# A change to a kernel

A Trainium2 kernel in raw Bass. Each change is traced through the code before it is run; then its result is given, and at the end why.

## The inputs

From the reference program:

~~~python
kernel_name = 'mk_seq_preln_d1_jaxref_r4_e22d92'
~~~

The reference program's inputs, by name, type and shape:

~~~text
L0_attn_x: float32 [4, 2048, 256]
L0_attn_mask: int32 [4, 512]
L0_attn_Wq: float32 [256, 256]
L0_attn_bq: float32 [256]
L0_attn_Wk: float32 [256, 256]
L0_attn_bk: float32 [256]
L0_attn_Wv: float32 [256, 256]
L0_attn_bv: float32 [256]
L0_attn_Wo: float32 [256, 256]
L0_attn_bo: float32 [256]
L0_ffn_router_w: float32 [8, 256]
L0_ffn_w1: float32 [8, 512, 256]
L0_ffn_b1: float32 [8, 512]
L0_ffn_w2: float32 [8, 256, 512]
L0_ffn_b2: float32 [8, 256]
~~~

## The kernel

This version passes the check below. Parts that the changes do not touch are left out, as marked.

~~~python
import math
from contextlib import ExitStack
import concourse.bass as bass
from concourse import mybir
F32, F16, BF16 = mybir.dt.float32, mybir.dt.float16, mybir.dt.bfloat16
I32, U32 = mybir.dt.int32, mybir.dt.uint32
ACT = mybir.ActivationFunctionType
ALU = mybir.AluOpType
AX = mybir.AxisListType
P = 128
B, S, D = 4, 2048, 256
H, HD = 16, 16
E, F = 8, 512
T = B * S
C = 128
STEPS = S // C
KC = D // P
VC = HD + 1
HC = H // KC
PAIRS = H // 2
STACK = 3 * 2 * HD
FC = F // P
MT = 256
CAP = T + MT
NT = (2 * T + E * (MT - 1)) // MT
DUMMY = E * CAP
ROWS = DUMMY + E * MT
ROW = D + 4
TOKEN, PROB1, PROB2, FIRST = range(D, ROW)
WS = 16.0
QS = 0.5
EPS = 1e-5
DEN_EPS = 1e-6 * QS * QS
C_IDENT, C_IOTA8, C_CAPS, C_TRI8, C_TILES = 0, 128, 136, 144, 208
C_POW, C_LN, C_PAD, C_TOKEN, C_END = 280, 284, 285, 287, 287 + STEPS * B
H_TRI, H_ONES, H_END = 0, 128, 256
B_IDENT, B_MASK, B_BLOCK, B_END = 0, P, P + C, P + C + KC * HC * VC
def constants():
# ... lines 39 to 56 left out
    b[:, B_BLOCK:] = np.tile(np.repeat(p[:, None] // HD == np.arange(HC), VC, axis=1), (1, KC))
    return f, h, b
def build(nc, x, wqkvo, bqk, bv, bo, rw, w1, b1, w2, b2, cf, ch, cb, out):
    qk_dram = nc.dram_tensor("qk_parts", (2, 2, 4, P, B * C), F16, kind="Internal").ap()
    xg_dram = nc.dram_tensor("expert_in", (ROWS, ROW), F32, kind="Internal").ap()
    x_steps = x.rearrange("(b i p) d -> i p b d", b=B, p=C)
    out_steps = out[0:T].rearrange("(b i p) d -> i p b d", b=B, p=C)
    with ExitStack() as ctx:
        def sem(name):
            return ctx.enter_context(nc.semaphore(name))
        def sb(name, shape, dt, where=ctx):
            return where.enter_context(nc.sbuf_tensor(name, shape, dt))
        def ps(name):
            return ctx.enter_context(nc.psum_tensor(name, [P, 512], F32))
        w1s = sb("w1s", [P, 2, E * KC, F], F16)
        was = sb("was", [P, 2, 4, KC, D], F16)
# ... lines 73 to 107 left out
        xT = sb("xT", [P, 2, KC, B * C], F16, att)
# ... lines 109 to 115 left out
        aT = sb("aT", [P, 2, KC, C], F16, att)
# ... lines 117 to 156 left out
        pF = [ps("pF0"), ps("pF1")]
        pS = [ps("pS0"), ps("pS1")]
        pO = ps("pO")
        pA = ps("pA")
# ... lines 161 to 165 left out
        mask16 = cbs[:, B_MASK:B_MASK + C].unsqueeze(1).to_broadcast([P, 4, C])
        route_bank = lambda c, b: [pR, pS[0], pS[1], pF[0]][b] if c == STEPS + 1 else pR
        route_copy = lambda c, b: xn[:, b] if c == STEPS + 1 else xn2T[:, b % 2].rearrange("p k n -> p (k n)")
        score_bank = lambda front, n: (pS + pF)[n] if not front else pS[n % 2]
        LOGITS, POS = KC * C, KC * C + B * E
        consts_in = sem("consts_in")
        cf_in = sem("cf_in")
        CONSTS = 16 * 7
# ... lines 174 to 177 left out
        wsplit_lo = sem("wsplit_lo")
# ... lines 179 to 187 left out
        xn_done, xr_in, xr_done = sem("xn_done"), sem("xr_in"), sem("xr_done")
        xT_ps, xT_hi, xT_lo = sem("xT_ps"), sem("xT_hi"), sem("xT_lo")
        qk_ps, qk_neg, qk_lin, qk_f = sem("qk_ps"), sem("qk_neg"), sem("qk_lin"), sem("qk_f")
        qk_hi, qk_lo, qk_out = sem("qk_hi"), sem("qk_lo"), sem("qk_out")
        stack_in = [sem("stack_in0"), sem("stack_in1")]
# ... lines 193 to 196 left out
        u_ps, ut_done, state_new = sem("u_ps"), sem("ut_done"), sem("state_new")
        aT_ps, aT_hi, aT_lo, wo_ps = sem("aT_ps"), sem("aT_hi"), sem("aT_lo"), sem("wo_ps")
        x1_done, x1_out = sem("x1_done"), sem("x1_out")
        xn2_done, xn2T_ps, xn2T_done, lg_ps = sem("xn2_done"), sem("xn2T_ps"), sem("xn2T_done"), sem("lg_ps")
# ... lines 201 to 206 left out
        TAB = 14
        RT = 11
        def front_of(j, c):
            return 2 * j + c, j + c // 2
        LOOP0, LOOP1 = 5, 15
        END = STEPS + 3
        def iterations(engine, body):
            body(0, 0)
            body(0, 1, back=False)
            body(0, 1, front=False)
            for c in range(2, LOOP0):
                body(0, c)
            with engine.Fori(0, (LOOP1 - LOOP0) // 2) as j:
                for c in (LOOP0, LOOP0 + 1):
                    body(j, c)
            for c in range(LOOP1, END):
                body(0, c)
        def real(j, c):
            return not isinstance(j, int) or 0 <= c < STEPS
# ... lines 226 to 233 left out
        W2E = E // W2Q
        rows_T = [pR, pF[0]]
        hidden = [pS, [pO, pA]]
        y_bank = [pU, pF[1]]
        def tiles(engine, body, first=-2):
            for c in range(first, 2):
                body(0, c)
            with engine.Fori(0, (NT - 5) // 2) as j:
                for c in (2, 3):
                    body(j, c)
            for c in range(2 + (NT - 5) // 2 * 2, NT):
                body(0, c)
        def is_tile(j, c):
            return not isinstance(j, int) or 0 <= c < NT
        def feature_rows(m, par):
            return qf[:, par, m] if m < 2 else kf[:, m - 2]
        def carry_wait(engine):
            engine.sem_inc(passed[engine.engine], 1)
        block = ctx.enter_context(nc.Block())
        @block.sync
        def _(sp):
# ... lines 255 to 262 left out
            sp.dma_start(w1raw[:], w1[:, 0:F]).then_inc(w1_in, 16)
            def body(j, c, front=True, back=True):
                i, _ = front_of(j, c)
                r, _ = front_of(j, c - 2)
                fr, ro, nx = front and real(j, c), real(j, c - 2), front and real(j, c + 1)
                for n in range(0 if c == 1 else 2 if c == 0 else 1 if nx else 0):
                    sp.wait_ge(xn_done, 4 * (i + n) + 4)
                    sp.dma_start(xs[:], x_steps[bass.ds(i + n + 1, 1)].rearrange("i p b d -> p (i b) d")).then_inc(x_in, 16)
                if ro:
                    sp.wait_ge(x1_done, 4 * r + 4)
                    sp.dma_start(out_steps[bass.ds(r, 1)].rearrange("i p b d -> p (i b) d"), x1[:]).then_inc(x1_out, 16)
                if fr:
                    par = c % 2
                    sp.dma_start(xr[:, par], x_steps[bass.ds(i, 1)].rearrange("i p b d -> p (i b) d")).then_inc(xr_in, 16)
                    sp.wait_ge(qk_hi, 4 * i + 4)
                    sp.wait_ge(qk_lo, 4 * i + 4)
                    if c >= 2:
                        sp.wait_ge(stack_in[par], 144 * (j + c // 2))
                    sp.dma_start(qk_dram[par].rearrange("h m p n -> p (h m) n"),
                                 qkhl[:].rearrange("p h m n -> p (h m) n")).then_inc(qk_out, 16)
                    sp.wait_ge(qk_out, 16 * i + 16)
                    if c >= 2:
                        sp.wait_ge(sc_ps, 16 * (i - 1))
                    else:
                        sp.wait_ge(wsplit_lo, 4)
                        sp.wait_ge(qst_zero, 2)
                    rows = qk_dram[par].rearrange("h (t k) p n -> h t (k p) n", t=2)
                    for part in range(3):
                        src = rows[part // 2, 1].rearrange("(a r) n -> r a n", r=2 * HD)
                        sp.dma_start(kst[2 * HD * part:2 * HD * (part + 1), par], src).then_inc(stack_in[par], 16)
                        src = rows[part % 2, 0].rearrange("(a e d) n -> e d a n", e=2, d=HD)
                        for e in range(2):
                            r0 = 2 * HD * part + HD * e
                            sp.dma_start(qst[r0:r0 + HD, par, :, e], src[e]).then_inc(stack_in[par], 16)
                if fr and nx:
                    sp.wait_ge(w1_lo, i + 1)
                    sp.dma_start(w1raw[:], w1[:, bass.ds(i * F + F, F)]).then_inc(w1_in, 16)
                if c == 2:
                    sp.wait_ge(pads_set, 2)
                    for n in range(E):
                        sp.dma_start(xg_dram[DUMMY + n * MT:DUMMY + (n + 1) * MT].rearrange("(s p) d -> p s d", p=P),
                                     pads[:]).then_inc(pads_out, 16)
                    sp.dma_start(out[T:T + MT].rearrange("(s p) d -> p s d", p=P), pads[:, :, 0:D]).then_inc(pads_out, 16)
                if c == STEPS:
                    for n in range(W2Q):
                        sp.wait_ge(*((sc_ps, 16 * STEPS) if n < W2Q // 2 else (o_ps, 4 * STEPS)))
                        sp.dma_start(w2raw[:, n * W2E:(n + 1) * W2E].rearrange("p e f d -> p (e f d)"),
                                     w2[:, n * W2E * FC * D:(n + 1) * W2E * FC * D]).then_inc(w2_in[n], 16)
                    sp.wait_ge(u_ps, 4 * STEPS)
                    sp.dma_start(b2s[:].rearrange("p e d -> p (e d)"), b2.partition_broadcast(P)).then_inc(b2_in, 16)
            iterations(sp, body)
            sp.wait_ge(tail_done, 1)
            for e in range(E):
                row = sp.value_load(tails_i[0:1, e:e + 1], min_val=0, max_val=ROWS - MT)
                sp.dma_start(xg_dram[bass.ds(row, MT)].rearrange("(s p) d -> p s d", p=P), pads[:]).then_inc(tail_out, 16)
            sp.wait_ge(tab, TAB)
            def load(j, c):
                t, th = front_of(j, c)
                if not is_tile(j, c):
                    return
                row = sp.value_load(table[0:1, 0, bass.ds(t, 1)], min_val=0, max_val=ROWS - MT)
                if c == 0:
                    sp.wait_ge(tail_out, 16 * E)
                    sp.wait_ge(pads_out, 16 * (E + 1))
                    for n in range(2):
                        sp.wait_ge(scat_out[n], 128 * STEPS // 2)
                if c >= 2:
                    sp.wait_ge(gt_ps, t - 1)
                    sp.wait_ge(meta, t - 1)
                sp.dma_start(xg[:, c % 2], xg_dram[bass.ds(row, MT), :].rearrange("(s p) d -> p s d", p=P)).then_inc(xg_in[c % 2], 16)
            tiles(sp, load, 0)
        @block.tensor
        def _(pe):
            def split3(out, lhs, rhs, n, first=True):
                terms = [(a, b_, k) for a, b_ in ((0, 0), (0, 1), (1, 0)) for k in range(n)]
                for t, (a, b_, k) in enumerate(terms):
                    mm = nc.tensor.matmul(out, lhs(a, k), rhs(b_, k), start=(t == 0), stop=(t == len(terms) - 1))
                return mm
            def body(j, c, front=True, back=True):
                i, _ = front_of(j, c)
                s, _ = front_of(j, c - 1)
                r, _ = front_of(j, c - 2)
                q, _ = front_of(j, c - 3)
                fr, bk, ro, sc = front and real(j, c), back and real(j, c - 1), real(j, c - 2), real(j, c - 3)
                turn_k = front and real(j, c - 1)
                par, sp_ = c % 2, (c - 1) % 2
                first_s, first_r = c == 1, c == 2
                def x_transposes(k):
                    if k == 0:
                        pe.wait_ge(xn_done, 4 * i + 4)
                    if c >= 1:
                        pe.wait_ge(v_done, 2 * i - 1 + k)
                    for b in range(B):
                        mm = nc.tensor.transpose(pF[k][:, b * C:(b + 1) * C], xn[:, b, k * P:(k + 1) * P], ident)
                    mm.then_inc(xT_ps, 1)
                def project(m):
                    if m == 0:
                        pe.wait_ge(xT_lo, 2 * i + 2)
                    if m >= 2:
                        pe.wait_ge(qk_lin, 4 * i + m - 1)
                    w, k0 = m // 2, (m % 2) * P
                    if c == 0 and m % 2 == 0:
                        pe.wait_ge(wsplit_lo, w + 1)
                    split3(pF[m % 2][:], lambda a, k: was[:, a, w, k, k0:k0 + P], lambda a, k: xT[:, a, k], KC).then_inc(qk_ps, 1)
                def values(n):
                    pe.wait_ge(qk_lin, 4 * i + 3 + n)
                    if c == 0 and n == 0:
                        pe.wait_ge(wsplit_lo, 4)
                    for b in (2 * n, 2 * n + 1):
                        mm = split3(pF[n][:, (b % 2) * D:(b % 2 + 1) * D], lambda a, k: xT[:, a, k, b * C:(b + 1) * C],
                                    lambda a, k: was[:, a, 2, k], KC)
                    mm.then_inc(v_ps, 1)
                def k_rows(n):
                    if n == 0:
                        pe.wait_ge(qk_f, 4 * s + 4)
                        if not first_s:
                            pe.wait_ge(ut_done, 4 * s)
                    else:
                        pe.wait_ge(kn_done, 2 * s + 1)
                    for b in (2 * n, 2 * n + 1):
                        for k in range(KC):
                            c0 = (b % 2) * D + k * P
                            mm = nc.tensor.transpose(pU[:, c0:c0 + P], kf[:, k, b * C:(b + 1) * C], ident)
                    mm.then_inc(kn_ps, 1)
                def scores(b, n):
                    g = 16 * s + 4 * b + n
                    if b == n == 0:
                        pe.wait_ge(stack_in[sp_], 144 * (j + (c - 1) // 2 + 1))
                    if not fr and b == 0 and n >= 2:
                        pe.wait_ge(v_done, min(2 * (c + 1), 2 * STEPS))
                    elif not (first_s and 4 * b + n < 2):
                        pe.wait_ge(sc_lo, g - 1 if fr or b == 0 else g - 3)
                    o = score_bank(fr, n)
                    nc.tensor.matmul(o[:], ident16, mask16, start=True, stop=False, skip_group_check=True)
                    for e in range(2):
                        pr = 2 * n + e
                        mm = nc.tensor.matmul(o[:, e * 2 * C:(e + 1) * 2 * C], kst[0:STACK, sp_, pr, b * C:(b + 1) * C],
                                              qst[0:STACK, sp_, pr, :, b * C:(b + 1) * C], start=False, stop=(e == 1),
                                              skip_group_check=True)
                    mm.then_inc(sc_ps, 1)
                def attend(b):
                    g = 4 * s + b
                    if first_s:
                        pe.wait_ge(zero_set, 1)
                    else:
                        pe.wait_ge(state_new, 4 * s - 3 + b)
                    if not (first_s and b == 0):
                        pe.wait_ge(at_done, g)
                    for k in range(KC):
                        nc.tensor.matmul(pO[:, k * HC * VC:(k + 1) * HC * VC], qf[:, sp_, k, b * C:(b + 1) * C], state[:, b, k],
                                         start=(k == 0), stop=False, skip_group_check=True)
                    pe.wait_ge(sc_lo, 4 * g + 4)
                    pe.wait_ge(v_lo, s + 1)
                    for h in range(H):
                        for a, b_ in ((0, 0), (0, 1), (1, 0)):
                            mm = nc.tensor.matmul(pO[:, h * VC:(h + 1) * VC], ahl[:, b % 2, a, h * C:(h + 1) * C],
                                                  vhl[:, sp_, b_, b, h * VC:(h + 1) * VC], start=False,
                                                  stop=(h == H - 1 and a == 1), skip_group_check=True)
                    mm.then_inc(o_ps, 1)
                    pe.wait_ge(kn_done, 2 * s + 2)
                    if not (first_s and b == 0):
                        pe.wait_ge(ut_done, g)
                    for k in range(KC):
                        mm = nc.tensor.matmul(pU[:, k * HC * VC:(k + 1) * HC * VC], kn[:, b, k * P:(k + 1) * P],
                                              v[:, sp_, b, k * HC:(k + 1) * HC].rearrange("p h c -> p (h c)"), start=True, stop=True)
                    mm.then_inc(u_ps, 1)
                def out_transpose(s, b):
                    g = 4 * s + b
                    pe.wait_ge(at_done, g + 1)
                    for k in range(KC):
                        mm = nc.tensor.transpose(pA[:, k * C:(k + 1) * C], at[:, k * P:(k + 1) * P], ident)
                    mm.then_inc(aT_ps, 1)
                def out_project(s, b):
                    g = 4 * s + b
                    pe.wait_ge(aT_lo, g + 1)
                    if not (first_s and b == 0):
                        pe.wait_ge(x1_done, g)
                    split3(pA[:, D:2 * D], lambda a, k: aT[:, a, k], lambda a, k: was[:, a, 3, k], KC).then_inc(wo_ps, 1)
                def route_transpose(b):
                    g = 4 * r + b
                    pe.wait_ge(xn2_done, g + 1)
                    if b == 0 and not first_r:
                        pe.wait_ge(slot_done, r)
                    for k in range(KC):
                        mm = nc.tensor.transpose(route_bank(c, b)[:, k * C:(k + 1) * C], xn2[:, c % 2, b, k * P:(k + 1) * P], ident)
                    mm.then_inc(xn2T_ps, 1)
                def route_logits(b):
                    g = 4 * r + b
                    pe.wait_ge(xn2T_done, g + 1)
                    for k in range(KC):
                        mm = nc.tensor.matmul(pR[:, LOGITS + b * E:LOGITS + (b + 1) * E],
                                              route_copy(c, b)[:, k * C:(k + 1) * C], rws[:, k],
                                              start=(k == 0), stop=(k == KC - 1))
                    mm.then_inc(lg_ps, 1)
                def route_positions():
                    pe.wait_ge(cnt_done, q + 1)
                    if c != 3:
                        pe.wait_ge(carry_done, q)
                    else:
                        pe.wait_ge(zero_set, 2)
                    o = pR[:, POS:POS + B * E]
                    nc.tensor.matmul(o, chs[:, H_TRI:H_TRI + P], cnt[:].rearrange("p b e -> p (b e)"), start=True, stop=False,
                                     skip_group_check=True)
                    for d in range(1, B):
                        nc.tensor.matmul(o[:, d * E:], chs[:, H_ONES:H_ONES + P],
                                         cnt[:, 0:B - d].rearrange("p b e -> p (b e)"), start=False, stop=False,
                                         skip_group_check=True)
                    nc.tensor.matmul(o, chs[:, H_ONES:H_ONES + P], carry[:].unsqueeze(1).to_broadcast([P, B, E]), start=False,
                                     stop=True, skip_group_check=True).then_inc(pos_ps, 1)
                if fr:
                    x_transposes(0)
                    x_transposes(1)
                if bk:
                    scores(0, 0)
                if ro:
                    out_transpose(r, 3)
                if bk:
                    scores(0, 1)
                if turn_k:
                    k_rows(0)
# ... lines 483 to 493 left out
                if bk:
                    scores(0, 2)
                if ro:
                    out_project(r, 3)
                if fr:
                    project(1)
                if bk:
                    scores(0, 3)
                if turn_k:
                    k_rows(1)
                if bk:
                    scores(1, 0)
                if fr:
                    project(2)
                if bk:
                    attend(0)
                    scores(1, 1)
                if fr:
                    project(3)
                if bk:
                    out_transpose(s, 0)
                    scores(1, 2)
                if ro:
                    route_transpose(0)
                if bk:
                    scores(1, 3)
                    out_project(s, 0)
                if ro:
                    route_logits(0)
                    route_transpose(1)
                if bk:
                    scores(2, 0)
                    attend(1)
                    scores(2, 1)
                if ro:
                    route_logits(1)
                    route_transpose(2)
                if fr:
                    values(0)
                if bk:
                    out_transpose(s, 1)
                    scores(2, 2)
                if ro:
                    route_logits(2)
                    route_transpose(3)
                if bk:
                    scores(2, 3)
                    out_project(s, 1)
                    scores(3, 0)
                    scores(3, 1)
                    attend(2)
                if ro:
                    route_logits(3)
                if bk:
                    scores(3, 2)
                    out_transpose(s, 2)
                    scores(3, 3)
                if fr:
                    values(1)
                if bk:
                    out_project(s, 2)
                    attend(3)
            pe.wait_ge(cf_in, 16)
            pe.wait_ge(consts_in, CONSTS)
            iterations(pe, body)
            pe.wait_ge(carry_done, STEPS)
            pe.wait_ge(slot_done, STEPS)
            nc.tensor.matmul(pR[:, 0:E], chs[:, H_ONES:H_ONES + P], carry[:], start=True, stop=True).then_inc(tot_ps, 1)
            def tile(j, c):
                t, th = front_of(j, c)
                def hidden_layer():
                    p1 = (c + 1) % 2
                    e = pe.value_load(table[0:1, 1, bass.ds(t + 1, 1)], min_val=0, max_val=E - 1)
                    pe.wait_ge(gt_lo, t + 2)
                    if c == -1:
                        pe.wait_ge(w1_lo, E * KC)
                    if c + 1 >= 2:
                        pe.wait_ge(gelu, 4 * t)
                    for f in range(FC):
                        mm = split3(hidden[p1][f // 2][:, (f % 2) * MT:(f % 2 + 1) * MT],
                                    lambda a, k: w1s[:, a, bass.ds(e * KC + k, 1), f * P:(f + 1) * P].rearrange("p e f -> p (e f)"),
                                    lambda a, k: gT[:, p1, a, k * MT:(k + 1) * MT], KC)
                        if f % 2:
                            mm.then_inc(h_ps, 1)
                def turn():
                    pe.wait_ge(xg_in[c % 2], 16 * (j + (c + 2) // 2 + 1))
                    if c + 2 >= 2:
                        pe.wait_ge(gt_lo, t + 1)
                    for k in range(KC):
                        for s in range(MT // P):
                            mm = nc.tensor.transpose(rows_T[c % 2][:, k * MT + s * P:k * MT + (s + 1) * P],
                                                     xg[:, c % 2, s, k * P:(k + 1) * P], ident)
                    mm.then_inc(gt_ps, 1)
                def second_layer():
                    e = pe.value_load(table[0:1, 1, bass.ds(t, 1)], min_val=0, max_val=E - 1)
                    pe.wait_ge(g_lo, t + 1)
                    if c == 0:
                        pe.wait_ge(w2_lo, W2Q)
                    if c >= 2:
                        pe.wait_ge(y_done, t - 1)
                    for s in range(MT // P):
                        mm = split3(y_bank[c % 2][:, s * D:(s + 1) * D], lambda a, f: ghl[:, c % 2, a, f, s * P:(s + 1) * P],
                                    lambda a, f: w2s[:, a, bass.ds(e, 1), f].rearrange("p e d -> p (e d)"), FC)
                    mm.then_inc(y_ps, 1)
                if c == -1:
# ... lines 599 to 610 left out
        def _(act):
            raw = kst[:].bitcast(F32).rearrange("p a b c -> p (a b c)")[:, 0:4 * KC * D]
            act.dma_start(cbs[:], cb).then_inc(consts_in, 16)
            act.dma_start(raw.rearrange("p (w n) -> p w n", w=4 * KC),
                          wqkvo.rearrange("w (k p) n -> p (w k) n", p=P)).then_inc(raw_in, 16)
            def normalise(i, half, first=False):
                if half == 0:
                    act.wait_ge(x_in, 16 * i + 16)
                    act.wait_ge(ln1_sh, i + 1)
                    if not first:
                        act.wait_ge(xT_ps, 2 * i)
                for b in (2 * half, 2 * half + 1):
                    nc.scalar.activation(xn[:, b], xs[:, b], ACT.Identity, bias=sh1[:, b:b + 1], scale=rs1[:, b:b + 1]).then_inc(xn_done, 1)
            for half in range(2):
                normalise(0, half, first=True)
            act.wait_ge(raw_in, 16)
            for w in range(4):
                nc.scalar.activation(was[:, 0, w], raw.rearrange("p (w k n) -> p w k n", w=4, k=KC)[:, w], ACT.Copy,
                                     scale=WS).then_inc(wsplit_hi, 1)
            act.wait_ge(cf_in, 16)
            act.wait_ge(consts_in, CONSTS)
            def body(j, c, front=True, back=True):
# ... lines 633 to 639 left out
                def kn_rows(n):
                    act.wait_ge(kn_ps, 2 * s + 1 + n)
                    if c >= 2:
                        act.wait_ge(u_ps, 4 * s)
                    nc.scalar.activation(kn[:, 2 * n:2 * n + 2].rearrange("p b d -> p (b d)"), pU[:], ACT.Copy).then_inc(kn_done, 1)
                def score_hi(b, n):
                    g = 16 * s + 4 * b + n
                    act.wait_ge(sc_ps, g + 1)
                    if n == 0 and not (c == 1 and b < 2):
                        act.wait_ge(o_ps, 4 * s + b - 1)
                    nc.scalar.activation(ahl[:, b % 2, 0, n * 4 * C:(n + 1) * 4 * C], score_bank(fr, n)[:], ACT.Relu).then_inc(sc_hi, 1)
                def x_hi(k):
                    act.wait_ge(xT_ps, 2 * i + k + 1)
                    if c >= 1:
                        act.wait_ge(v_ps, 2 * i)
                    nc.scalar.activation(xT[:, 0, k], pF[k][:], ACT.Copy).then_inc(xT_hi, 1)
                def feature_in(m):
                    act.wait_ge(qk_ps, 4 * i + m + 1)
                    if not (c == 0 and m < 2):
                        act.wait_ge(qk_f, 4 * i + m - 1)
                    e_, l_ = et[:, m % 2], lt[:, m % 2]
                    nc.scalar.activation(e_, pF[m % 2][:], ACT.Relu, bias=negb[:, m:m + 1], scale=-1.0 / WS).then_inc(qk_neg, 1)
                    nc.scalar.activation(l_, pF[m % 2][:], ACT.Relu, bias=linb[:, m:m + 1], scale=QS / WS).then_inc(qk_lin, 1)
                def feature_exp(m):
                    e_ = et[:, m % 2]
                    act.wait_ge(qk_neg, 8 * i + 2 * m + 1)
                    nc.scalar.activation(e_, e_, ACT.Exp, bias=cfs[:, C_LN:C_LN + 1], scale=-1.0).then_inc(qk_neg, 1)
                def feature(m):
                    feature_in(m)
                    feature_exp(m)
                def qk_high(m):
                    act.wait_ge(qk_f, 4 * i + m + 1)
                    if c >= 1:
                        act.wait_ge(qk_out, 16 * i)
                    nc.scalar.activation(qkhl[:, 0, m], feature_rows(m, par), ACT.Copy).then_inc(qk_hi, 1)
                def v_high():
                    act.wait_ge(v_done, 2 * i + 2)
                    if c >= 2:
                        act.wait_ge(o_ps, 4 * (i - 1))
                    nc.scalar.activation(vhl[:, par, 0].rearrange("p b n -> p (b n)"),
                                         v[:, par].rearrange("p b h c -> p (b h c)"), ACT.Copy).then_inc(v_hi, 1)
                def row_copy(b):
                    g = 4 * r + b
                    act.wait_ge(xn2T_ps, g + 1)
                    if c != STEPS + 1 and not (c == 2 and b < 2):
                        act.wait_ge(lg_ps, g - 1)
                    nc.scalar.activation(route_copy(c, b), route_bank(c, b)[:, 0:KC * C],
                                         ACT.Copy).then_inc(xn2T_done, 1)
                def out_hi(s, b):
                    g = 4 * s + b
                    act.wait_ge(aT_ps, g + 1)
                    nc.scalar.activation(aT[:, 0].rearrange("p k n -> p (k n)"), pA[:, 0:KC * C], ACT.Copy).then_inc(aT_hi, 1)
                def w1_high():
                    act.wait_ge(w1_in, 16 * i + 16)
                    nc.scalar.activation(w1s[:, 0, bass.ds(i, 1)].rearrange("p i f -> p (i f)"), w1raw[:], ACT.Copy,
                                         scale=WS).then_inc(w1_hi, 1)
                if fr:
                    x_hi(0)
                    x_hi(1)
                if bk:
                    score_hi(0, 0)
                if ro:
                    out_hi(r, 3)
                if bk:
                    score_hi(0, 1)
                if turn_k:
                    kn_rows(0)
                if sc:
                    act.wait_ge(top_gap, q + 1)
                    nc.scalar.activation(pd[:, 1], pd[:, 0], ACT.Exp).then_inc(top_exp, 1)
                if c == STEPS + 1:
                    w2_high(0)
                    w2_high(1)
                if fr and c >= 2:
                    w1_high()
                if fr:
                    feature(0)
                if bk:
                    score_hi(0, 2)
                if fr:
                    feature(1)
                if bk:
                    score_hi(0, 3)
                if turn_k:
                    kn_rows(1)
                if fr:
                    qk_high(0)
                if bk:
                    score_hi(1, 0)
                if fr:
                    feature(2)
                    qk_high(1)
                if bk:
                    score_hi(1, 1)
                if bk:
                    out_hi(s, 0)
                    score_hi(1, 2)
                if ro:
                    row_copy(0)
                if bk:
                    score_hi(1, 3)
                if c == 1 and not front:
                    normalise(i + 1, 0)
                    normalise(i + 1, 1)
                    w1_high()
                if fr:
                    feature(3)
                    qk_high(2)
                if bk:
                    score_hi(2, 0)
                if ro:
# ... lines 751 to 779 left out
            def w2_high(n):
                act.wait_ge(w2_in[n], 16)
                nc.scalar.activation(w2s[:, 0, n * W2E:(n + 1) * W2E].rearrange("p e f d -> p (e f d)"),
                                     w2raw[:, n * W2E:(n + 1) * W2E].rearrange("p e f d -> p (e f d)"), ACT.Copy,
                                     scale=WS).then_inc(w2_hi, 1)
# ... lines 785 to 790 left out
                def gelus():
                    e = act.value_load(table[0:1, 1, bass.ds(t + 1, 1)], min_val=0, max_val=E - 1)
                    if c + 1 >= 2:
                        act.wait_ge(g_lo, t)
                    for f in range(FC):
                        act.wait_ge(h_ps, 2 * t + 3 + f // 2)
                        nc.scalar.activation(g[:, p1, f], hidden[p1][f // 2][:, (f % 2) * MT:(f % 2 + 1) * MT], ACT.Gelu,
                                             bias=b1s[:, bass.ds(e * FC + f, 1)], scale=1.0 / WS).then_inc(gelu, 1)
                def rows_high():
                    act.wait_ge(gt_ps, t + 3)
                    if c + 2 >= 2:
                        act.wait_ge(h_ps, 2 * t + 2)
                    nc.scalar.activation(gT[:, c % 2, 0], rows_T[c % 2][:], ACT.Copy).then_inc(gt_hi, 1)
# ... lines 804 to 818 left out
        def _(dve):
            V = nc.vector
# ... lines 821 to 824 left out
            def norm_moments(i, st, mv, ve, sems):
                dve.wait_ge(sems[0], 4 * i + 4)
                carry_wait(dve)
                for b in range(B):
                    V.bn_aggr(mv[:, b], st[:, b]).then_inc(sems[1], 1)
                dve.wait_ge(sems[1], 4 * i + 4)
                V.tensor_scalar(ve[:], mv[:, :, 1], EPS, None, ALU.add).then_inc(sems[2], 1)
            def stats2(s, b):
                dve.wait_ge(x1_done, 4 * s + b + 1)
                V.bn_stats(st2[:, b], x1[:, b]).then_inc(ln2_st, 1)
            def norm1_stats(i):
                dve.wait_ge(x_in, 16 * i + 16)
                for b in range(B):
                    V.bn_stats(st1[:, b], xs[:, b]).then_inc(ln1_st, 1)
            def norm1_shift(i, first=False):
                dve.wait_ge(ln1_rs, i + 1)
                if not first:
                    dve.wait_ge(xn_done, 4 * i)
                V.scalar_tensor_tensor(sh1[:], mv1[:, :, 0], -1.0, rs1[:], ALU.mult, ALU.mult).then_inc(ln1_sh, 1)
            def body(j, c, front=True, back=True):
# ... lines 845 to 850 left out
                par, sp_, rp, qp = c % 2, (c - 1) % 2, c % 2, (c - 3) % 2
                def score_lo(b, n):
                    dve.wait_ge(sc_hi, 16 * s + 4 * b + n + 1)
                    cols = slice(n * 4 * C, (n + 1) * 4 * C)
                    V.scalar_tensor_tensor(ahl[:, b % 2, 1, cols], score_bank(fr, n)[:], 0.0, ahl[:, b % 2, 0, cols], ALU.max,
                                           ALU.subtract).then_inc(sc_lo, 1)
                def x_lo(k):
                    dve.wait_ge(xT_hi, 2 * i + k + 1)
                    V.tensor_tensor(xT[:, 1, k], pF[k][:], xT[:, 0, k], ALU.subtract).then_inc(xT_lo, 1)
                def norm2_apply(half):
                    if half == 0:
                        dve.wait_ge(ln2_rs, r + 1)
                        if c >= 4:
                            dve.wait_ge(scat_out[rp], 128 * rh)
                    for b in (2 * half, 2 * half + 1):
                        V.tensor_scalar(xn2[:, rp, b, 0:D], x1[:, b], mv2[:, b, 0:1], rs2[:, b:b + 1], ALU.subtract,
                                        ALU.mult).then_inc(xn2_done, 1)
                def attention(b):
                    g = 4 * s + b
                    dve.wait_ge(o_ps, g + 1)
                    o = pO[:, 0:H * VC].rearrange("p (h c) -> p h c", c=VC)
                    V.tensor_scalar(rden[:, 0], o[:, :, HD], DEN_EPS, None, ALU.add).then_inc(den_add, 1)
                    dve.wait_ge(den_add, g + 1)
                    V.reciprocal(rden[:, 1], rden[:, 0]).then_inc(den_rec, 1)
                    dve.wait_ge(den_rec, g + 1)
                    if not (c == 1 and b == 0):
                        dve.wait_ge(aT_ps, g)
                    V.tensor_tensor(at[:].rearrange("p (h c) -> p h c", c=HD), o[:, :, 0:HD],
                                    rden[:, 1].unsqueeze(2).to_broadcast([P, H, HD]), ALU.mult).then_inc(at_done, 1)
                def state_part(b):
                    g = 4 * s + b
                    dve.wait_ge(u_ps, g + 1)
                    if not (c == 1 and b == 0):
                        dve.wait_ge(state_new, g)
                    V.tensor_tensor(ut[:], pU[:, 0:KC * HC * VC], block_mask, ALU.mult).then_inc(ut_done, 1)
                def out_lo(s, b):
                    g = 4 * s + b
                    dve.wait_ge(aT_hi, g + 1)
                    V.tensor_tensor(aT[:, 1].rearrange("p k n -> p (k n)"), pA[:, 0:KC * C], aT[:, 0].rearrange("p k n -> p (k n)"),
                                    ALU.subtract).then_inc(aT_lo, 1)
                def residual(s, b, buffer):
                    g = 4 * s + b
                    dve.wait_ge(wo_ps, g + 1)
                    if b == 0:
                        dve.wait_ge(xr_done, s + 1)
                        if c >= 2:
                            dve.wait_ge(x1_out, 16 * s)
                            dve.wait_ge(xn2_done, 4 * s)
                    V.scalar_tensor_tensor(x1[:, b], pA[:, D:2 * D], 1.0 / WS, xr[:, buffer, b], ALU.mult, ALU.add).then_inc(x1_done, 1)
                    stats2(s, b)
                def values(n):
                    dve.wait_ge(v_ps, 2 * i + 1 + n)
                    if c >= 2 and n == 0:
                        dve.wait_ge(u_ps, 4 * (i - 1))
                    V.scalar_tensor_tensor(v[:, par, 2 * n:2 * n + 2, :, 0:HD],
                                           pF[n][:].rearrange("p (b h c) -> p b h c", b=2, h=H), 1.0 / WS,
                                           bvs[:].rearrange("p (h c) -> p h c", h=H).unsqueeze(1).to_broadcast([P, 2, H, HD]),
                                           ALU.mult, ALU.add).then_inc(v_done, 1)
                links = [0]
                def link(step, ins):
                    links[0] = links[0] % RT + 1
                    ins.then_inc(rt, 1)
                    dve.wait_ge(rt, RT * step + links[0])
# ... lines 914 to 931 left out
                def row_data():
                    links[0] = 5
                    V.tensor_copy(token_col[:, qp, :, TOKEN], cfs[:, bass.ds(q * B + C_TOKEN, B)])
                    V.tensor_copy(xn2[:, qp, :, FIRST], ixf[:, :, 0])
                    dve.wait_ge(top_exp, q + 1)
                    link(q, V.tensor_scalar(pd[:, 0], pd[:, 1], 1.0, None, ALU.add))
                    link(q, V.reciprocal(pd[:, 0], pd[:, 0]))
                    V.tensor_copy(xn2[:, qp, :, PROB1], pd[:, 0])
                    V.tensor_tensor(xn2[:, qp, :, PROB2], pd[:, 0], pd[:, 1], ALU.mult)
                def router_slots():
                    dve.wait_ge(pos_ps, q + 1)
                    caps = cfs[:, C_CAPS:C_CAPS + E].unsqueeze(1).to_broadcast([P, B, E])
                    link(q, V.tensor_tensor(pos[:], pR[:, POS:POS + B * E].rearrange("p (b e) -> p b e", b=B), caps, ALU.add))
                    link(q, V.tensor_tensor(sel[:], oh[:], pos[:].unsqueeze(2).to_broadcast([P, B, 2, E]), ALU.mult))
                    link(q, V.tensor_reduce(slf[:], sel[:].rearrange("p b t e -> p (b t) e"), AX.X, ALU.add))
                    if c >= 5:
                        dve.wait_ge(scat_out[qp], 128 * qh)
                    V.tensor_copy(cur[:, qp], slf[:]).then_inc(slot_done, 1)
                    with nc.allow_low_precision("counts up to 128 are exact in float16"):
                        link(q, V.tensor_reduce(ctmp[:], cnt[:].rearrange("p b e -> p e b"), AX.X, ALU.add))
                        V.tensor_tensor(carry[:], carry[:], ctmp[:], ALU.add).then_inc(carry_done, 1)
                    assert links[0] == RT, links
                def w1_low():
                    dve.wait_ge(w1_hi, i + 1)
                    V.scalar_tensor_tensor(w1s[:, 1, bass.ds(i, 1)].rearrange("p i f -> p (i f)"), w1raw[:], WS,
                                           w1s[:, 0, bass.ds(i, 1)].rearrange("p i f -> p (i f)"), ALU.mult, ALU.subtract).then_inc(w1_lo, 1)
                if fr:
                    x_lo(0)
                    x_lo(1)
                if c == 0:
                    for w in range(1, 4):
                        attention_weight(w)
                if bk:
                    score_lo(0, 0)
                if ro:
                    out_lo(r, 3)
                    residual(r, 2, c % 2)
                if bk:
                    score_lo(0, 1)
                if sc and c != STEPS:
                    row_data()
                if sc and c < STEPS:
                    router_slots()
                if bk:
                    score_lo(0, 2)
                if ro:
                    residual(r, 3, c % 2)
                if ro and c != STEPS:
                    norm_moments(r, st2, mv2, ve2, (ln2_st, ln2_mv, ln2_ve))
                if sc and c > STEPS:
                    router_slots()
                if bk:
                    score_lo(0, 3)
                    score_lo(1, 0)
                if fr and c >= 2:
                    w1_low()
                if bk:
                    attention(0)
                    state_part(0)
                if c == STEPS:
                    norm_moments(r, st2, mv2, ve2, (ln2_st, ln2_mv, ln2_ve))
                    row_data()
                    router_slots()
                if ro:
                    norm2_apply(0)
                if bk:
                    score_lo(1, 1)
                    out_lo(s, 0)
                    score_lo(1, 2)
                if ro:
                    norm2_apply(1)
                if bk:
                    score_lo(1, 3)
                    residual(s, 0, sp_)
                    score_lo(2, 0)
                if nx:
                    norm1_stats(i + 1)
                if bk:
                    attention(1)
                    state_part(1)
                    score_lo(2, 1)
                if nx:
                    norm_moments(i + 1, st1, mv1, ve1, (ln1_st, ln1_mv, ln1_ve))
                if bk:
                    out_lo(s, 1)
                    score_lo(2, 2)
                    score_lo(2, 3)
                if fr:
                    values(0)
                if bk:
                    residual(s, 1, sp_)
                if nx:
                    norm1_shift(i + 1)
                if bk:
                    score_lo(3, 0)
                    score_lo(3, 1)
                    attention(2)
                    state_part(2)
                    score_lo(3, 2)
                    out_lo(s, 2)
                    score_lo(3, 3)
                if fr:
                    values(1)
                if ro:
                    router()
                if c == 0 or c == 1 and not front:
                    w1_low()
                if bk:
                    attention(3)
                    state_part(3)
                if c == 0:
                    for n in range(2):
                        V.tensor_copy(pads[:].bitcast(I32)[:, n, TOKEN:TOKEN + 1], cfs[:, C_PAD + n:C_PAD + n + 1]).then_inc(pads_set, 1)
            norm1_stats(0)
            norm_moments(0, st1, mv1, ve1, (ln1_st, ln1_mv, ln1_ve))
            norm1_shift(0, first=True)
            dve.wait_ge(cf_in, 16)
            dve.wait_ge(consts_in, CONSTS)
            V.tensor_scalar(negb[:], bqks[:], -1.0, None, ALU.mult).then_inc(bias_prep, 1)
            V.tensor_scalar(linb[:], bqks[:], QS, None, ALU.mult).then_inc(bias_prep, 1)
            raw = kst[:].bitcast(F32).rearrange("p a b c -> p (a b c)")[:, 0:4 * KC * D].rearrange("p (w k n) -> p w k n", w=4, k=KC)
            def attention_weight(w):
                dve.wait_ge(wsplit_hi, w + 1)
                V.scalar_tensor_tensor(was[:, 1, w], raw[:, w], WS, was[:, 0, w], ALU.mult, ALU.subtract).then_inc(wsplit_lo, 1)
            attention_weight(0)
            V.memset(pads[:].rearrange("p s d -> p (s d)"), 0.0)
            def w2_low(n):
                dve.wait_ge(w2_hi, n + 1)
                lot = lambda x: x.rearrange("p e f d -> p (e f d)")
                V.scalar_tensor_tensor(lot(w2s[:, 1, n * W2E:(n + 1) * W2E]), lot(w2raw[:, n * W2E:(n + 1) * W2E]), WS,
                                       lot(w2s[:, 0, n * W2E:(n + 1) * W2E]), ALU.mult, ALU.subtract).then_inc(w2_lo, 1)
            iterations(dve, body)
            done = [0]
            def chain(ins):
                done[0] += 1
                ins.then_inc(tab, 1)
                dve.wait_ge(tab, done[0])
# ... lines 1069 to 1071 left out
            V.tensor_tensor(tails_i[:], tiles_f[0:1, 0], caps[0:1], ALU.add).then_inc(tail_done, 1)
            chain(V.tensor_scalar(tiles_i[:], tiles_f[:, 0], float(MT - 1), None, ALU.add))
            chain(V.tensor_scalar(tiles_i[:], tiles_i[:], int(math.log2(MT)), None, ALU.logical_shift_right))
            chain(V.tensor_copy(tiles_f[:, 1], tiles_i[:]))
            mine = tiles_f[:, 1]
# ... lines 1077 to 1085 left out
            chain(V.tensor_tensor(tj[:, 2], number, tj[:, 1], ALU.subtract))
            V.tensor_scalar(tile_expert[:], tj[:, 0], float(E - 1), None, ALU.min)
            chain(V.tensor_scalar(tj[:, 3], tj[:, 0], float(CAP), None, ALU.mult))
            chain(V.scalar_tensor_tensor(table[:, 0], tj[0:1, 2], float(MT), tj[0:1, 3], ALU.mult, ALU.add))
            chain(V.tensor_copy(table[:, 1], tile_expert[0:1]))
# ... lines 1091 to 1093 left out
            def tile(j, c):
# ... lines 1095 to 1116 left out
                if is_tile(j, c):
# ... lines 1118 to 1126 left out
                    for s in range(MT // P):
                        weight = row_prob[:, bass.ds(t, 1), s:s + 1].rearrange("p t s -> p (t s)")
                        V.tensor_scalar(yt[:, c % 2, s], yt[:, c % 2, s], weight, None, ALU.mult).then_inc(y_done, 1)
            tiles(dve, tile)
        @block.gpsimd
        def _(pool):
            G = nc.gpsimd
            pool.wait_ge(cf_in, 16)
            def rstd(i, ve, rs, made, done):
                pool.wait_ge(made, i + 1)
                G.tensor_tensor(rs[:], ve[:], cfs[:, C_POW:C_POW + B], ALU.pow).then_inc(done, 1)
            def add_bo(i, c):
                pool.wait_ge(xr_in, 16 * i + 16)
                G.tensor_tensor(xr[:, c % 2], xr[:, c % 2], bos[:].unsqueeze(1).to_broadcast([P, B, D]), ALU.add).then_inc(xr_done, 1)
            def body(j, c, front=True, back=True):
                i, _ = front_of(j, c)
                s, _ = front_of(j, c - 1)
# ... lines 1144 to 1147 left out
                par, sp_, qp = c % 2, (c - 1) % 2, (c - 3) % 2
                def feature(m):
                    pool.wait_ge(qk_neg, 8 * i + 2 * m + 2)
                    pool.wait_ge(qk_lin, 4 * i + m + 1)
                    if c >= 2 and m == 0:
                        pool.wait_ge(o_ps, 4 * (i - 1))
                    if c >= 1 and m == 2:
                        pool.wait_ge(kn_ps, 2 * i)
                    G.tensor_tensor(feature_rows(m, par), et[:, m % 2], lt[:, m % 2], ALU.add).then_inc(qk_f, 1)
                def low(m):
                    pool.wait_ge(qk_hi, 4 * i + m + 1)
                    G.tensor_tensor(qkhl[:, 1, m], feature_rows(m, par), qkhl[:, 0, m], ALU.subtract).then_inc(qk_lo, 1)
                def state_add(b):
                    g = 4 * s + b
                    pool.wait_ge(ut_done, g + 1)
                    pool.wait_ge(o_ps, g + 1)
                    sb_ = state[:, b].rearrange("p k n -> p (k n)")
                    G.tensor_tensor(sb_, sb_, ut[:], ALU.add).then_inc(state_new, 1)
                def scatter(b):
                    if b == 0:
                        pool.wait_ge(slot_done, q + 1)
                        carry_wait(pool)
                    for t in range(2):
                        G.indirect_dma_start(xg_dram, bass.IndirectOffsetOnAxis(ap=cur[:, qp, 2 * b + t:2 * b + t + 1], axis=0),
                                             xn2[:, qp, b], None).then_inc(scat_out[qp], 16)
                def v_low():
                    pool.wait_ge(v_hi, i + 1)
                    G.tensor_tensor(vhl[:, par, 1].rearrange("p b n -> p (b n)"), v[:, par].rearrange("p b h c -> p (b h c)"),
                                    vhl[:, par, 0].rearrange("p b n -> p (b n)"), ALU.subtract).then_inc(v_lo, 1)
                if nx and c < 2:
                    rstd(i + 1, ve1, rs1, ln1_ve, ln1_rs)
                if fr:
                    feature(0)
                if ro:
                    rstd(r, ve2, rs2, ln2_ve, ln2_rs)
                if fr:
                    feature(1)
                    low(0)
                    feature(2)
                    low(1)
                if c == 1 and not front:
# ... lines 1189 to 1221 left out
            def tile(j, c):
# ... lines 1223 to 1235 left out
                for s in range(MT // P):
                    G.indirect_dma_start(out, bass.IndirectOffsetOnAxis(ap=to_token[:, c % 2, s:s + 1], axis=0), yt[:, c % 2, s],
                                         None, compute_op=ALU.add).then_inc(added, 16)
            pool.wait_ge(tab, TAB)
            tiles(pool, tile, 0)
            pool.wait_ge(added, 32 * NT)
def kernel(**inputs):
# ... lines 1243 to 1264 left out
    for name, val in data.items():
        arrays[name] = np.ascontiguousarray(val)
        args.append(nc.dram_tensor(name, arrays[name].shape, mybir.dt.from_np(arrays[name].dtype), kind="ExternalInput").ap())
    args.append(nc.dram_tensor("out", (T + MT, D), F32, kind="ExternalOutput").ap())
# ... lines 1269 to 1272 left out
~~~

## The check

Each version is built for the chip and then run in the instruction-level simulator with its race detector on. The run must end, and the outputs must be finite and agree with the reference within bounds. A version can fail by a data race, a semaphore race, a deadlock, NaN or inf, wrong values, a read of memory that it has not written, or a refusal by the build. The simulator fills memory that was never written with NaN and refuses most reads of bytes that still belong to an earlier tile.

## Change 1, to the kernel above

~~~diff
--- before.py
+++ after.py
@@ -333,9 +333,11 @@
             tiles(sp, load, 0)
         @block.tensor
         def _(pe):
-            def split3(out, lhs, rhs, n, first=True):
-                terms = [(a, b_, k) for a, b_ in ((0, 0), (0, 1), (1, 0)) for k in range(n)]
+            def split3(out, lhs, rhs, n, parts=((0, 0), (0, 1), (1, 0)), low_wait=None):
+                terms = [(a, b_, k) for a, b_ in parts for k in range(n)]
                 for t, (a, b_, k) in enumerate(terms):
+                    if low_wait and t == 2 * n:
+                        pe.wait_ge(*low_wait)
                     mm = nc.tensor.matmul(out, lhs(a, k), rhs(b_, k), start=(t == 0), stop=(t == len(terms) - 1))
                 return mm
             def body(j, c, front=True, back=True):
@@ -357,13 +359,15 @@
                     mm.then_inc(xT_ps, 1)
                 def project(m):
                     if m == 0:
-                        pe.wait_ge(xT_lo, 2 * i + 2)
+                        pe.wait_ge(xT_lo, 2 * i + 1)
+                        pe.wait_ge(xT_hi, 2 * i + 2)
                     if m >= 2:
                         pe.wait_ge(qk_lin, 4 * i + m - 1)
                     w, k0 = m // 2, (m % 2) * P
                     if c == 0 and m % 2 == 0:
                         pe.wait_ge(wsplit_lo, w + 1)
-                    split3(pF[m % 2][:], lambda a, k: was[:, a, w, k, k0:k0 + P], lambda a, k: xT[:, a, k], KC).then_inc(qk_ps, 1)
+                    split3(pF[m % 2][:], lambda a, k: was[:, a, w, k, k0:k0 + P], lambda a, k: xT[:, a, k], KC,
+                           ((0, 0), (1, 0), (0, 1)), (xT_lo, 2 * i + 2) if m == 0 else None).then_inc(qk_ps, 1)
                 def values(n):
                     pe.wait_ge(qk_lin, 4 * i + 3 + n)
                     if c == 0 and n == 0:
@@ -540,11 +544,11 @@
                     scores(2, 3)
                     out_project(s, 1)
                     scores(3, 0)
+                if ro:
+                    route_logits(3)
+                if bk:
                     scores(3, 1)
                     attend(2)
-                if ro:
-                    route_logits(3)
-                if bk:
                     scores(3, 2)
                     out_transpose(s, 2)
                     scores(3, 3)
@@ -713,10 +717,11 @@
                 if fr and c >= 2:
                     w1_high()
                 if fr:
-                    feature(0)
+                    feature_in(0)
                 if bk:
                     score_hi(0, 2)
                 if fr:
+                    feature_exp(0)
                     feature(1)
                 if bk:
                     score_hi(0, 3)
@@ -970,10 +975,10 @@
                     score_lo(0, 1)
                 if sc and c != STEPS:
                     row_data()
+                if bk:
+                    score_lo(0, 2)
                 if sc and c < STEPS:
                     router_slots()
-                if bk:
-                    score_lo(0, 2)
                 if ro:
                     residual(r, 3, c % 2)
                 if ro and c != STEPS:
@@ -1004,11 +1009,12 @@
                     score_lo(1, 3)
                     residual(s, 0, sp_)
                     score_lo(2, 0)
+                if bk:
+                    attention(1)
+                    state_part(1)
                 if nx:
                     norm1_stats(i + 1)
                 if bk:
-                    attention(1)
-                    state_part(1)
                     score_lo(2, 1)
                 if nx:
                     norm_moments(i + 1, st1, mv1, ve1, (ln1_st, ln1_mv, ln1_ve))
~~~

### Trace

1. The diff, hunk by hunk.
 - `split3`: `first` is dropped, `parts` and `low_wait` are added, and a PE wait can come before term `t == 2 * n`.
 - `project`: the entry wait on `xT_lo` drops from 2i+2 to 2i+1, a wait on `xT_hi` 2i+2 is added, the term order becomes (0,0),(1,0),(0,1), and `low_wait` is given for m == 0. Touches xT, was, pF[0], pF[1].
 - PE: `route_logits(3)` moves from after `attend(2)` to just after `scores(3, 0)`. Touches pR, lg_ps, xn2T_done.
 - ACT: `feature(0)` is split, with `score_hi(0, 2)` between `feature_in(0)` and `feature_exp(0)`. Touches et, lt, qk_neg, qk_lin, sc_hi.
 - DVE: `score_lo(0, 2)` goes ahead of `router_slots()`.
 - DVE: `attention(1)` and `state_part(1)` go ahead of `norm1_stats(i + 1)`.

2. `split3` itself. With KC = 2, project's terms are t=0,1 for (0,0), t=2,3 for (1,0) and t=4,5 for (0,1). In project, `a` indexes `was` and `b_` indexes `xT`, so `xT[:, 1]` is first read at t=4, and `t == 2 * n` puts the wait exactly there. `start` remains t=0 and `stop` t=5, so the same six products accumulate in one group. Other callers use the default parts, and no printed call passes `first`.

3. Is every xT byte ready? The hi halves are written by `x_hi(k)`, each incrementing xT_hi; 2i+2 covers both k. For i=0 the entry values are xT_lo 1 and xT_hi 2, and xT_lo 2 before t=4. For i=7 they are 15, 16 and 16; for i=15, 31, 32 and 32. Each semaphore has one producer engine, and the Trainium skill's PSUM page gives ScalarE and VectorE strict FIFO queues, with engine-attached updates firing on completion. So xT_lo 2i+1 is `x_lo(0)`. Was's low half for w=0 is covered by `wsplit_lo` w+1 at c == 0, which still precedes the group.

4. Is there a PSUM collision from starting early? `project(0)` overwrites pF[0], whose readers are `x_hi(0)` and `x_lo(0)`; both are covered at entry. `x_lo(1)` may still read pF[1], a different bank. `project(1)` writes pF[1] with no wait of its own, but the mid-group wait for xT_lo 2i+2 sits earlier on the PE stream, inside `project(0)`, and xT_hi 2i+2 covers `x_hi(1)`. The later xT overwrite still waits v_ps. Both banks are free when they are written.

5. `route_logits(3)`. It waits `xn2T_done` 4r+4, which `row_copy(3)` posts on ACT. `row_copy(3)` needs `route_transpose(3)`, already issued before `scores(2, 3)`, and lg_ps 4r+2, posted by `route_logits(1)`. The position of `row_copy(3)` on ACT is in the left-out lines 751 to 779. A cycle would need it to stand behind `score_hi(3, 1)` or something needing that: `scores(3, 1)` now follows the logits. If it stands behind `score_hi(3, 0)` or earlier, `scores(3, 0)` has already been issued and nothing circles. `score_hi(3, 0)` waits o_ps 4s+2, which is `attend(1)`, also earlier. The printed lines show no cycle; the position itself is unseen.

6. Does the earlier write collide in pR? The logits for b=3 go to columns LOGITS+24..31. The ACT copy out of pR is finished by xn2T_done 4r+4. `router_slots` on DVE reads pR, and `route_transpose(0)` waits slot_done r (or r=0 has no predecessor), earlier on PE. `router()` reads logits; its wait is left out, but lg_ps for b=3 is now only posted earlier, with the same count 4r+4 and the same order after `route_logits(2)`. At c = STEPS+1, `bk` is false, so the PE order there is unchanged.

7. The ACT split. `feature_in(0)` posts qk_neg 8i+1 and qk_lin 4i+1; `score_hi(0, 2)` touches ahl and the score bank only; `feature_exp(0)` waits qk_neg 8i+1 and posts 8i+2. Pool's `feature(0)` waits 8i+2, so et is complete. `feature_in(1)` uses the other et/lt slot and follows the exp, so counts 8i+3 and 8i+4 are unchanged.
 Can `score_hi(0, 2)` block the exp forever? It needs `scores(0, 2)`, which waits sc_lo 16s+1, i.e. `score_lo(0, 0)`. The PE's `k_rows(0)` waits qk_f 4s+4, the previous step's features. DVE before `score_lo(0, 0)` needs only xT_hi. No link goes back to this step's exp. At c=0 and at the front-only c=1, `bk` is false and nothing stands between.

8. DVE `score_lo(0, 2)` before `router_slots`. It waits sc_hi 16s+3. On ACT ahead of that stand `out_hi(r, 3)`, `kn_rows(0)`, the top_exp activation, `w1_high` and `feature_in(0)`; the last needs `project(0)`. Does any need this step's slots? The visible slot_done wait in the PE body, in `route_transpose(0)`, comes after `scores(0, 3)`, and the carry wait in `route_positions` asks q, satisfied by the previous step. `out_project(r, 3)` follows `scores(0, 2)` and wants x1_done 4r+3, from `residual(r, 2)`, already issued. For c=3 (s=2), sc_hi 35 is reached without slot_done 1. The `rt` chain count in `links` is untouched by `score_lo`, so the assert to RT holds. At c = STEPS neither moved block runs in that place. Lines 483 to 493 on PE are unseen, yet only cnt_done and carry_done q are shown for positions.

9. `attention(1)` before `norm1_stats`. It waits o_ps 4s+2 from `attend(1)`, which needs at_done 4s+1, sc_lo through (1,3), and `scores(2, 0)`, which asks sc_lo 16s+7; all are issued earlier on DVE. `out_project(s, 0)` has `out_lo(s, 0)` earlier too. `state_part(1)` waits state_new 4s+1 from Pool. Could Pool sit in `rstd(i+1)` first? The printed top-of-body one applies only when c < 2, where `nx` and `bk` do not hold together. A later one waits ln1_ve, posted by `norm_moments`, which follows `state_part(1)` in both versions, so the move adds no wait there. `norm_moments` still waits ln1_st 4(i+1)+4 before reading st1. The xs refill waits xn_done, which follows this step's shift, so the later stats read is safe.

10. Weighing: no operand, size or allocation changes. The riskiest new access is the overlap of `project` with `x_lo(1)`, closed by `pe.wait_ge(*low_wait)` at t=4. The remaining doubt is deadlock through the unseen place of `row_copy(3)` on ACT. No printed line produces a failure, so a pass is expected.

Verdict before the run: it passes the check (chance of passing: 86 in 100).

### Result

The version passed the check.

## Why change 1 passed

A near version failed with a data race:

~~~text
PsumBankConflict: PSUM bank conflict (core 0): PE WRITE(pF0) and the earlier DVE READ(pF0) both use PSUM bank 0, partitions 0-31, and nothing orders them: the earlier instruction is DVE instruction #19 and engine PE is only synchronized with DVE instructions through #17.
Prior Instruction I-7565 : DVE TensorTensor wait:S[xT_hi]>=1 out=[dt.float16@xT_set+1024:[[2048, 128], [1, 512]]] in=[dt.float32@pF0_set:[[512, 128], [1, 512]], dt.float16@xT_set:[[2048, 128], [1, 512]]] op=AluOpType.subtract  update:S[xT_lo]++1
[cut]
~~~

From that version to this one:

~~~diff
--- before.py
+++ after.py
@@ -360,4 +360,5 @@
                 def project(m):
                     if m == 0:
+                        pe.wait_ge(xT_lo, 2 * i + 1)
                         pe.wait_ge(xT_hi, 2 * i + 2)
                     if m >= 2:
@@ -438,9 +439,8 @@
                 def out_project(s, b):
                     g = 4 * s + b
-                    pe.wait_ge(aT_hi, g + 1)
+                    pe.wait_ge(aT_lo, g + 1)
                     if not (first_s and b == 0):
                         pe.wait_ge(x1_done, g)
-                    split3(pA[:, D:2 * D], lambda a, k: aT[:, a, k], lambda a, k: was[:, a, 3, k], KC,
-                           low_wait=(aT_lo, g + 1)).then_inc(wo_ps, 1)
+                    split3(pA[:, D:2 * D], lambda a, k: aT[:, a, k], lambda a, k: was[:, a, 3, k], KC).then_inc(wo_ps, 1)
                 def route_transpose(b):
                     g = 4 * r + b
~~~

The easiest place to break is the early start of `project(0)`. It writes pF[0], the bank that `x_lo(0)` reads on DVE. The entry wait on `xT_lo` 2i+2 had covered both `x_lo` halves. The change keeps `pe.wait_ge(xT_lo, 2 * i + 1)`, which `x_lo(0)` posts, so that read has completed before the first matmul. The new `xT_hi` 2i+2 covers both ACT copies. `low_wait` then holds term t=4, the first to read `xT[:, 1]`, until `x_lo(1)` is done. Coming earlier on the PE stream, it also keeps `project(1)` off pF[1].

The near version lacked that `xT_lo` line. Its message names a PE write of pF0 against a DVE TensorTensor with `wait:S[xT_hi]>=1` that reads pF0 and updates `xT_lo`: `x_lo(0)` of the first step. The PE write is likely the first matmul of `project(0)`. `xT_hi` orders PE only after ACT, not after the DVE subtraction, and the data wait at t=4 comes after the bank is already written.

The rule is in the message and in the Trainium skill's PSUM page: a TensorE write and a VectorE read of one bank and quadrant at once are a collision, raised as an error on trn2.

The trace in hindsight. The forecast was right. Step 4 decided it: `x_hi(0)` and `x_lo(0)` are both "covered at entry", which is the line the near version lacked. Step 8 is false in "At c = STEPS neither moved block runs in that place": at c = 16, `bk` is real(0, 15), so `score_lo(0, 2)` does run there; only `router_slots` does not, so the order is unchanged. Its "only cnt_done and carry_done q are shown for positions" also leaves out the wait on `zero_set` 2 that stands in place of `carry_done` at c = 3; no slot work is printed as posting it. Step 10 names `low_wait` as the closing line; the near version had that wait and failed on the missing `xT_lo` 2i+1. Step 5 left the place of `row_copy(3)` open, and steps 8 and 9 rested partly on unseen PE and Pool lines and the unseen DVE `nx`; the run settles these for the simulator, with no deadlock.

To carry over. When a wait is split so that a matmul group can start before its low-half operand is ready, check separately that every reader of the output PSUM bank on other engines is finished before the first matmul, not only that each operand is ready at its own term.
